# A change to a kernel

A Trainium2 kernel in raw Bass. Each change is traced through the code before it is run; then its result is given, and at the end why.

## The inputs

From the reference program:

~~~python
kernel_name = 'mk_cond_resid_d2_seqx_r4_488e15'
~~~

The reference program's inputs, by name, type and shape:

~~~text
x: float32 [4, 512, 256]
cond_1024: float32 [4, 256]
L0_cond_base_up: float32 [256, 256]
L0_cond_base_down: float32 [256, 256]
L0_cond_ln_gamma: float32 [256]
L0_cond_ln_beta: float32 [256]
L0_cond_W1: float32 [256, 256]
L0_cond_bias1: float32 [256]
L0_cond_W2: float32 [256, 8192]
L0_cond_bias2: float32 [8192]
L1_cond_Wx: float32 [256, 256]
L1_cond_Wh: float32 [256, 256]
L1_cond_b: float32 [256]
~~~

## The kernel

This version passes the check below. Parts that the changes do not touch are left out, as marked.

~~~python
from contextlib import ExitStack
import concourse.bass as bass
from concourse import mybir
F32 = mybir.dt.float32
BF16 = mybir.dt.bfloat16
ALU = mybir.AluOpType
ACT = mybir.ActivationFunctionType
AX = mybir.AxisListType
P = 128
RANK = 8
LN_EPS = 1e-5
TS = 16
PAIR = 2 * TS
NPART = 3
def adaptive_lowrank_then_recurrence(nc, x, cond, base_up, base_down, ln_gamma, ln_beta, W1, bias1, W2,
                                     bias2, Wx, Wh, b_rnn, out):
    B, T, D = x.shape
    K2 = D // P
    NTYPE = 4
    A1, B1, A2, B2 = range(NTYPE)
    Q = B * RANK
# ... lines 22 to 32 stand in the diff
    assert B * PAIR == P
    assert Q == 32 and K2 == 2 and D == 256 and T == 512 and NCH == 4
    with ExitStack() as ctx:
        def sb(name, shape, dt=F32):
            return ctx.enter_context(nc.sbuf_tensor(name, shape, dt))
        def sem(name):
            return ctx.enter_context(nc.semaphore(name))
        bank = [ctx.enter_context(nc.psum_tensor(f"bank{i}", [P, 512], F32)) for i in range(8)]
        cond_sb = sb("cond_sb", [B, D])
        gamma_sb = sb("gamma_sb", [B, D])
# ... lines 43 to 49 stand in the diff
        down_sb = sb("down_sb", [P, K2, D])
        wx_sb = sb("wx_sb", [P, K2, D])
        wh_sb = sb("wh_sb", [P, K2, D])
        b_rows = sb("b_rows", [NPART, D])
        zeros = sb("zeros", [P, P])
        ident = sb("ident", [P, P])
# ... lines 56 to 62 stand in the diff
        std = sb("std", [B, 1])
        rstd = sb("rstd", [B, 1])
        cn = sb("cn", [B, D])
        eps_sb = sb("eps_sb", [B, 1])
        cT = sb("cT", [P, K2, B])
# ... lines 68 to 79 stand in the diff
        xT = sb("xT", [P, K2, B, T])
        u_sb = sb("u_sb", [P, B, P])
        v_sb = sb("v_sb", [Q, 2, B, HQ])
        mid0 = sb("mid0", [P, K2, B, P])
        mid_fill = sb("mid_fill", [P, K2, P])
        x2T = sb("x2T", [P, K2, T * B])
        whp = [sb(f"whp{i}", [P, K2, D], BF16) for i in range(NPART)]
        wxp = [sb(f"wxp{i}", [P, K2, D], BF16) for i in range(NPART)]
        wres = sb("wres", [P, 2, K2, D])
        b_part = sb("b_part", [NPART, 2, D], BF16)
        b_res = sb("b_res", [NPART, 2, D])
        b3 = sb("b3", [NPART, NPART, D])
        b3h = sb("b3h", [P, D], BF16)
        xp = [sb(f"xp{i}", [P, K2, TC], BF16) for i in range(NPART)]
        x_res = sb("x_res", [P, K2, TC])
        h_ring = w2_sb[:, :, A2:].rearrange("p k j n -> p k (j n)")[:, :, 0:RING * W].rearrange(
# ... lines 96 to 99 left out
        y_sb = sb("y_sb", [P, K2, B, PAIR])
        o_sb = sb("o_sb", [P, D])
# ... lines 102 to 105 left out
        ld_gb = sem("ld_gb")
        ld_w1 = sem("ld_w1")
        ld_bias2 = sem("ld_bias2")
# ... lines 109 to 119 stand in the diff
        std_ready = sem("std_ready")
        cn_ready = sem("cn_ready")
        condT_ready = sem("condT_ready")
# ... lines 123 to 127 left out
        tr_ready = sem("tr_ready")
        tr_moved = sem("tr_moved")
        upT_psum = sem("upT_psum")
# ... lines 131 to 136 stand in the diff
        b1T_ready = sem("b1T_ready")
        u_psum = sem("u_psum")
        u_ready = sem("u_ready")
        v_psum = sem("v_psum")
        v_ready = sem("v_ready")
        mid_psum = sem("mid_psum")
        mid_ready = sem("mid_ready")
        up_psum = sem("up_psum")
        x2_first = sem("x2_first")
        x2_rest = sem("x2_rest")
        a2m_ready = sem("a2m_ready")
        b1m_ready = sem("b1m_ready")
        low_psum = sem("low_psum")
        low_moved = sem("low_moved")
        rows_psum = sem("rows_psum")
        rows_moved = sem("rows_moved")
        fmid_psum = sem("fmid_psum")
        fmid_ready = sem("fmid_ready")
        fup_psum = sem("fup_psum")
        x2_fill = sem("x2_fill")
# ... lines 157 to 169 left out
        yT_ready = sem("yT_ready")
        o_ready = sem("o_ready")
# ... lines 172 to 199 stand in the diff
            for pair in range(NPAIR):
                body(pair, pair == 0, pair == NPAIR - 1)
        @block.sync
        def _(sp):
            w2v = W2.rearrange("(k p) (j n) -> k p j n", p=P, j=NTYPE)
            def load_x(n):
# ... lines 206 to 215 stand in the diff
            sp.dma_start(wx_sb[:], Wx.rearrange("(k p) n -> p k n", p=P)).then_inc(ld_rnn, 16)
            sp.dma_start(wh_sb[:], Wh.rearrange("(k p) n -> p k n", p=P)).then_inc(ld_rnn, 16)
# ... lines 218 to 220 left out
            def write_pair(done_pair):
                sp.wait_ge(o_ready, done_pair + 1)
                for b in range(B):
                    sp.dma_start(out[b, bass.ds(done_pair * PAIR, PAIR), :],
                                 o_sb[PAIR * b:PAIR * (b + 1), :]).then_inc(out_done, 16)
            def output(pair, first, last):
                if not first:
                    write_pair(pair - 1)
                if last:
                    write_pair(pair)
            over_pairs(output)
            sp.wait_ge(out_done, 16 * B * NPAIR)
        @block.gpsimd
        def _(pool):
            nc.gpsimd.memset(zeros[:], 0.0).then_inc(pool_step, 1)
            nc.gpsimd.memset(ones[:], 1.0).then_inc(const_ready, 1)
            nc.gpsimd.memset(b3h[:], 0.0).then_inc(pool_step, 1)
            nc.gpsimd.memset(eps_sb[:], LN_EPS).then_inc(const_ready, 1)
            pool.wait_ge(pool_step, 2)
            nc.gpsimd.affine_select(out=ident[:], in_=zeros[:], compare_op=ALU.not_equal, fill=1.0, base=0,
                                    pattern=[[-1, P]], channel_multiplier=1).then_inc(const_ready, 1)
            nc.gpsimd.affine_select(out=sel3[:].rearrange("p q r -> p (q r)"), in_=zeros[:],
                                    compare_op=ALU.not_equal, fill=1.0, base=0,
# ... lines 244 to 251 stand in the diff
                ins.then_inc(pool_step, 1)
                pool.wait_ge(pool_step, count[0])
            def parts(src, dst):
                then_wait(nc.gpsimd.tensor_copy(dst[0][:], src[:]))
                then_wait(nc.gpsimd.tensor_tensor(wres[:, 0], src[:], dst[0][:], ALU.subtract))
                then_wait(nc.gpsimd.tensor_copy(dst[1][:], wres[:, 0]))
                then_wait(nc.gpsimd.tensor_tensor(wres[:, 1], wres[:, 0], dst[1][:], ALU.subtract))
                return nc.gpsimd.tensor_copy(dst[2][:], wres[:, 1])
# ... lines 260 to 267 left out
            row = ident[0:NPART, 0:NPART]
            then_wait(nc.gpsimd.tensor_scalar(b3[:, 0], b_part[:, 0], row[:, 0:1], None, ALU.mult))
            then_wait(nc.gpsimd.tensor_scalar(b3[:, 1], b_part[:, 1], row[:, 1:2], None, ALU.mult))
            then_wait(nc.gpsimd.tensor_scalar(b3[:, 2], b_res[:, 1], row[:, 2:3], None, ALU.mult))
            then_wait(nc.gpsimd.tensor_tensor(b3[:, 0], b3[:, 0], b3[:, 1], ALU.add))
            nc.gpsimd.tensor_tensor(b3h[0:NPART], b3[:, 0], b3[:, 2], ALU.add).then_inc(bp_ready, 1)
            pool.wait_ge(ld_rnn, 32)
# ... lines 275 to 294 stand in the diff
            for m in range(K2):
                nc.scalar.copy(h_start[:, m, 0:B], bank[7][:, B * m:B * (m + 1)]).then_inc(h_ready, 1)
            for k in range(K2):
                act.wait_ge(tr_ready, k + 1)
                nc.scalar.copy(xT[:, k, :, 0:P], bank[6 - k][:].rearrange("p (b t) -> p b t", b=B)).then_inc(
                    tr_moved, 1)
            act.wait_ge(hpre_ready, 1)
            act.wait_ge(ld_w1, 32)
            for m in range(K2):
                nc.scalar.activation(gT[:, m, :], bank[7][:, 32 + B * m:32 + B * (m + 1)], ACT.Gelu,
# ... lines 305 to 316 stand in the diff
                nc.scalar.copy(xp[0][:], x2T[:, :, bass.ds(col0, TC)]).then_inc(xp1_ready, 1)
            def x_part2(tile_no):
                act.wait_ge(xr_ready, tile_no + 1)
                nc.scalar.copy(xp[1][:], x_res[:]).then_inc(xp2_ready, 1)
            act.wait_ge(x2_first, K2)
            x_part1(0)
            x_part2(0)
            def move_rows(done_pair):
                act.wait_ge(yT_ready, K2 * (done_pair + 1))
# ... lines 326 to 337 stand in the diff
                for s in range(PAIR):
                    tile, i = 2 * pair + s // TS, s % TS
                    for m in range(K2):
                        act.wait_ge(z_ready, 2 * PAIR * pair + 2 * s + m + 1)
                        zt = zbank(s // TS, s % 2, m)[:, B * (s % TS // 2):B * (s % TS // 2 + 1)]
                        nc.scalar.activation(h_ring[:, m, slot(pair, s), 0:B], zt, ACT.Tanh).then_inc(h_ready, 1)
                    if not (last and s >= TS):
                        if i == 0:
                            if tile + 1 in REST:
                                act.wait_ge(x2_rest, REST[tile + 1])
                            if (tile + 1) % (P // TS) == 0:
                                act.wait_ge(x2_fill, B * K2 * ((tile + 1) // (P // TS)))
                            if tile > 2:
                                act.wait_ge(y_ready, tile - 2)
                            x_part1((PAIR * pair + TS * (s // TS + 1)) * B)
                        if i == 1:
# ... lines 354 to 362 stand in the diff
            over_pairs(states)
        @block.vector
        def _(dve):
            steps = [0]
            def then_wait(ins):
                steps[0] += 1
                ins.then_inc(dve_step, 1)
# ... lines 370 to 375 left out
            then_wait(nc.vector.tensor_scalar(cn[:], cond_sb[:], mv[:, 0:1], rstd[:], ALU.subtract, ALU.mult))
            dve.wait_ge(ld_gb, 32)
            then_wait(nc.vector.tensor_tensor(cn[:], cn[:], gamma_sb[:], ALU.mult))
            nc.vector.tensor_tensor(cn[:], cn[:], beta_sb[:], ALU.add).then_inc(cn_ready, 1)
            dve.wait_ge(const_ready, 4)
            nc.vector.tensor_reduce(rmask[:], sel3[:].rearrange("p q r -> p r q"), AX.X, ALU.add)
            then_wait(nc.vector.tensor_reduce(bmask[:], sel3[:].rearrange("p (j b) r -> p b j r", b=B), AX.XY,
                                              ALU.add))
            dve.wait_ge(cT_psum, 1)
            nc.vector.tensor_copy(cT[:].rearrange("p k b -> p (k b)"),
# ... lines 386 to 410 stand in the diff
                                        bank[6][0:Q, B * HQ * h:B * HQ * (h + 1)].rearrange("p (b t) -> p b t", b=B),
                                        bmask[0:Q].unsqueeze(2).broadcast_to([Q, B, HQ]), ALU.mult).then_inc(
                                            v_ready, 1)
            def make_x2(n, t0, t1):
# ... lines 415 to 421 stand in the diff
            def x_res1(tile_no, col0):
                dve.wait_ge(xp1_ready, tile_no + 1)
                nc.vector.tensor_tensor(x_res[:], x2T[:, :, bass.ds(col0, TC)], xp[0][:],
                                        ALU.subtract).then_inc(xr_ready, 1)
            def x_part3(tile_no):
                dve.wait_ge(xp2_ready, tile_no + 1)
                nc.vector.tensor_tensor(xp[2][:], x_res[:], xp[1][:], ALU.subtract).then_inc(xp3_ready, 1)
            dve.wait_ge(x2_first, K2)
            x_res1(0, 0)
            x_part3(0)
            def output_sum(p, col0, in_pair):
                if p == 0 and not (isinstance(in_pair, int) and in_pair == 0):
                    dve.wait_ge(yT_ready, K2 * in_pair)
                for k in range(K2):
                    last = nc.vector.tensor_tensor(
                        y_sb[:, k, :, TS * p:TS * (p + 1)],
                        x2T[:, k, bass.ds(col0, TC)].rearrange("p (t b) -> p b t", b=B),
# ... lines 439 to 474 stand in the diff
                    q = s % 2
                    tile, i = 2 * pair + s // TS, s % TS
                    for k in range(K2):
                        dve.wait_ge(h_ready, 2 * PAIR * pair + 2 * s + k + 1)
# ... lines 479 to 481 left out
                    for k in range(K2):
                        dve.wait_ge(r_ready, 2 * PAIR * pair + 2 * s + k + 1)
                        nc.vector.tensor_tensor(l_ring[:, k, q, 0:B], r_ring[:, k, q, 0:B], r_hi[:, k, q, 0:B],
                                                ALU.subtract).then_inc(l_ready, 1)
                    if not (last and s >= TS):
                        if i == 1:
                            x_res1(tile + 1, (PAIR * pair + TS * (s // TS + 1)) * B)
                        if i == 2:
                            x_part3(tile + 1)
                    if s == SUMS and not first:
                        output_sum(1, (PAIR * pair - TS) * B, pair - 1)
                    if s == TS + SUMS:
# ... lines 494 to 505 stand in the diff
            over_pairs(residues)
        @block.tensor
        def _(pe):
            zeros_h = zeros[:].bitcast(BF16)
            pe.wait_ge(pool_step, 1)
            for _ in range(WARM):
                nc.tensor.matmul(bank[0][:, 0:D], zeros_h[:, 0:P], zeros_h[:, 0:D], start=True, stop=True)
            pe.wait_ge(const_ready, 4)
            pe.wait_ge(ld_cond, 16)
            for k in range(K2):
# ... lines 516 to 524 stand in the diff
                for b in range(B):
                    last = nc.tensor.transpose(bank[6 - k][:, P * b:P * (b + 1)], x_sb[:, b, 0, P * k:P * (k + 1)],
                                               ident[:])
                last.then_inc(tr_ready, 1)
            def base_down_product(m, k):
                pe.wait_ge(tr_moved, k + 1)
                nc.tensor.matmul(columns(bank[4 + m][:]), down_sb[:, k, P * m:P * (m + 1)], xT[:, k, :, 0:P],
                                 start=(k == 0), stop=False, skip_group_check=True)
# ... lines 533 to 550 stand in the diff
                                 mid0[:, k].rearrange("p b t -> p (b t)"), start=(k == 0), stop=False,
                                 skip_group_check=True)
            def v_product(h, k):
                last = nc.tensor.matmul(columns(bank[6][0:Q, B * HQ * h:B * HQ * (h + 1)]), b1T[:, k],
                                        mid0[:, k, :, HQ * h:HQ * (h + 1)], start=(k == 0), stop=(k == K2 - 1))
                if k == K2 - 1:
# ... lines 557 to 570 stand in the diff
                last = nc.tensor.transpose(bank[7][:, 16 + B * k:16 + B * (k + 1)], cn[:, P * k:P * (k + 1)],
                                           ident[0:B, 0:B])
            last.then_inc(cT_psum, 1)
            pe.wait_ge(ld_down, 16)
            base_down_product(0, 0)
            pe.wait_ge(ld_w1, 32)
            pe.wait_ge(cT_ready, 1)
            for m in range(K2):
                for k in range(K2):
# ... lines 580 to 628 stand in the diff
                if halves[0] == 0 and pairs[0] == (0, 0):
                    nc.tensor.matmul(zb, b3h[:, P * m:P * (m + 1)], ones[:], start=True, stop=False,
                                     skip_group_check=True)
                for k in halves:
                    for w, v in pairs:
# ... lines 634 to 639 stand in the diff
                    if not (isinstance(done_pair, int) and done_pair == 0):
# ... lines 641 to 688 stand in the diff
                last.then_inc(rows_psum, 1)
            def recurrence(pair, first, last):
                for s in range(PAIR):
                    p, q = s // TS, s % 2
                    tile, i = 2 * pair + p, s % TS
                    col0 = B * (s % TS // 2)
                    done = 2 * PAIR * pair + 2 * s
                    def product(part, k, m, rhs, stop=False):
                        n = B if stop else W
                        return nc.tensor.matmul(zbank(p, q, m)[:, col0:col0 + n], whp[part][:, k, P * m:P * (m + 1)],
                                                rhs[:, 0:n],
                                                start=False, stop=stop, skip_group_check=True)
                    for k in range(K2):
                        pe.wait_ge(h_ready, done + k + 1)
# ... lines 703 to 705 left out
                    pe.wait_ge(r_ready, done + 1)
# ... lines 707 to 709 left out
                    pe.wait_ge(r_ready, done + 2)
                    for part in range(2):
                        product(part, 1, 0, r_hi[:, 1, q, :])
                    pe.wait_ge(l_ready, done + 1)
                    product(0, 0, 0, l_ring[:, 0, q, :])
                    pe.wait_ge(l_ready, done + 2)
                    product(0, 1, 0, l_ring[:, 1, q, :], stop=True).then_inc(z_ready, 1)
                    for part in range(2):
                        product(part, 1, 1, r_hi[:, 1, q, :])
                    product(0, 0, 1, l_ring[:, 0, q, :])
# ... lines 720 to 745 stand in the diff
            pe.wait_ge(wxp_ready, 1)
            pe.wait_ge(bp_ready, 1)
            for arrived, pairs in ((xp1_ready, PAIRS6[0:3]), (xp2_ready, PAIRS6[3:5]), (xp3_ready, PAIRS6[5:6])):
                pe.wait_ge(arrived, 1)
                for q in range(2):
                    for m in range(K2):
                        input_products(0, q, m, range(K2), pairs)
# ... lines 753 to 773 left out
~~~

## The check

Each version is built for the chip and then run in the instruction-level simulator with its race detector on. The run must end, and the outputs must be finite and agree with the reference within bounds. A version can fail by a data race, a semaphore race, a deadlock, NaN or inf, wrong values, a read of memory that it has not written, or a refusal by the build. The simulator fills memory that was never written with NaN and refuses most reads of bytes that still belong to an earlier tile.

## Change 1, to the kernel above

~~~diff
--- before.py
+++ after.py
@@ -22,11 +22,13 @@
     WCOL = D * RANK
     CH = 512
     NCH = WCOL // CH
+    NPC = NCH // 2
     NTT = T // P
     NTILE = T // TS
     NPAIR = NTILE // 2
     RING = 2 * PAIR
     TC = TS * B
+    DC = CH // RANK
     W = 52
     HQ = P // 2
     WARM = 16
@@ -43,7 +45,7 @@
         beta_sb = sb("beta_sb", [B, D])
         w1_sb = sb("w1_sb", [P, K2, D])
         bias1_sb = sb("bias1_sb", [P, K2])
-        bias2_sb = sb("bias2_sb", [NTYPE, WCOL])
+        bias2_sb = sb("bias2_sb", [2 * NTYPE, NPC, CH])
         w2_sb = sb("w2_sb", [P, K2, NTYPE, WCOL])
         x_sb = sb("x_sb", [P, B, NTT, D])
         up_sb = sb("up_sb", [P, K2, D])
@@ -56,7 +58,7 @@
         sel3 = sb("sel3", [P, P // RANK, RANK])
         rmask = sb("rmask", [P, RANK])
         bmask = sb("bmask", [P, B])
-        quadrant = sb("quadrant", [NTYPE, NTYPE, Q])
+        quadrant = sb("quadrant", [2 * NTYPE, 2 * NTYPE, Q])
         ones = sb("ones", [P, TC // 2], BF16)
         stats = sb("stats", [B, 6])
         mv = sb("mv", [B, 2])
@@ -68,12 +70,11 @@
         gT = sb("gT", [P, K2, B])
         gRep = sb("gRep", [P, K2, B, RANK])
         wmul = sb("wmul", [P, 2, CH])
-        fac = sb("fac", [P, D])
+        fac = [sb(f"fac{h}", [P, NPC, 2, DC]) for h in range(2)]
         a2T = sb("a2T", [P, K2, Q])
         b1T = sb("b1T", [P, K2, Q])
-        facm = sb("facm", [P, B, D])
-        b1m = sb("b1m", [Q, B, D])
-        b2s = sb("b2s", [P, D])
+        a2m = sb("a2m", [P, B, D])
+        b1m = sb("b1m", [P, B, D])
         upT = sb("upT", [P, K2, D])
         wd = sb("wd", [P, B, K2, D])
         wu = sb("wu", [P, B, K2, D])
@@ -109,11 +110,12 @@
         ld_x = [sem(f"ld_x{n}") for n in range(NTT)]
         ld_down = sem("ld_down")
         ld_up = sem("ld_up")
-        ld_w2 = [[[sem(f"ld_w2_{h}_{c}_{k}") for k in range(K2)] for c in range(NCH)] for h in range(2)]
+        ld_w2 = [[[sem(f"ld_w2_{h}_{c}_{k}") for k in range(K2)] for c in range(NPC)] for h in range(2)]
         ld_b = sem("ld_b")
         ld_rnn = sem("ld_rnn")
         const_ready = sem("const_ready")
         pool_step = sem("pool_step")
+        zeroed = sem("zeroed")
         dve_step = sem("dve_step")
         quadrant_ready = sem("quadrant_ready")
         var_ready = sem("var_ready")
@@ -131,6 +133,10 @@
         upT_ready = sem("upT_ready")
         w_ready = [sem(f"w_ready{h}") for h in range(2)]
         fac_ready = [sem(f"fac_ready{h}") for h in range(2)]
+        a2_ready = sem("a2_ready")
+        b2_ready = sem("b2_ready")
+        a1_ready = sem("a1_ready")
+        b1_ready = sem("b1_ready")
         a2T_psum = sem("a2T_psum")
         a2T_ready = sem("a2T_ready")
         b1T_psum = sem("b1T_psum")
@@ -172,28 +178,42 @@
         out_done = sem("out_done")
         block = ctx.enter_context(nc.Block())
         HALVES = ((A2, B2), (A1, B1))
+        ROWS0, ROWS1 = slice(0, Q), slice(2 * Q, 3 * Q)
+        ODD0, ODD1 = slice(Q, 2 * Q), slice(3 * Q, 4 * Q)
+        def factor(h, rows):
+            return fac[h][rows].rearrange("p c e n -> p (c e n)")
         def slot(pair, s):
             return (PAIR * pair + s) % RING
         def state_before(pair, s, k):
             return h_start[:, k] if pair == 0 and s == 0 else h_ring[:, k, slot(pair, s - 1)]
         def state_hi_before(pair, s, k):
             return h_start_hi[:, k] if pair == 0 and s == 0 else h_hi[:, k, slot(pair, s - 1)]
-        SUMS, TURN, ROWS, PREFETCH = 3, 4, 5, 8
-        LOW, UNIT, ROWS_STEP = 1, 3, 12
+        SUMS, TURN, ROWS = 3, 4, 5
+        FILL, NJ, TURN_ROWS = 10, 5, 12
+        FIRST_J = 2
         NUNIT = B * (NTT - 1)
-        REST = {2: 2, 4: 5, 6: 6}
-        def unit_of(tile):
-            return 1 + (tile - UNIT) // B, (tile - UNIT) % B
-        def is_unit(tile):
-            return UNIT <= tile < UNIT + NUNIT
+        NMAKE = B * 8
+        NFILL = NMAKE + 4 * (NUNIT - B)
+        MOVE = (4, 5, 8, 9, 10)
+        REST = {2: 2, 4: 4, 6: 6}
+        INPUTS = (11, 11, 0, 11, 10, 9)
+        LOW_DOWN, LOW_UP, MID, UP = range(4)
+        def job(tile, j):
+            n = NJ * tile + j - FIRST_J
+            if not 0 <= n < NFILL:
+                return None
+            if n < NMAKE:
+                b, w = n // 8, n % 8
+                return (LOW_DOWN, LOW_UP, MID, UP)[w // 2], b, w % 2
+            return (MID, UP)[(n - NMAKE) % 4 // 2], B + (n - NMAKE) // 4, (n - NMAKE) % 2
+        def unit_of(u):
+            return 1 + u // B, u % B
+        def last_unit(u):
+            return B * K2 * (u // B + 1)
         def zbank(p, q, m):
             return bank[4 * p + 2 * q + m]
-        def low_out(tile, s):
-            return bank[4 * (1 - tile % 2) + 1 + s % 3][:, P:P + D]
-        def fmid_out(tile, m):
-            return bank[4 * (1 - tile % 2) + 1 + m][:, P:2 * P]
-        def fup_out(tile, n):
-            return bank[4 * (1 - tile % 2) + 3 - 2 * n][:, P:2 * P]
+        def job_out(tile, j):
+            return bank[4 * (1 - tile % 2) + 1 + j % 3][:, P:P + D]
         def rows_out(tile):
             return bank[4 * (1 - tile % 2) + 3][:, 2 * P:4 * P]
         def over_pairs(body):
@@ -206,10 +226,11 @@
                 sp.dma_start(x_sb[:, :, n], x[:, P * n:P * (n + 1)].rearrange("b p d -> p b d")).then_inc(ld_x[n], 16)
             def load_w2(h):
                 j = min(HALVES[h])
-                for c in range(NCH):
+                for c in range(NPC):
                     for k in range(K2):
-                        sp.dma_start(w2_sb[:, k, j:j + 2, CH * c:CH * (c + 1)],
-                                     w2v[k, :, j:j + 2, CH * c:CH * (c + 1)]).then_inc(ld_w2[h][c][k], 16)
+                        sp.dma_start(w2_sb[:, k, j:j + 2, 2 * CH * c:2 * CH * (c + 1)],
+                                     w2v[k, :, j:j + 2, 2 * CH * c:2 * CH * (c + 1)]).then_inc(ld_w2[h][c][k], 16)
+            sp.dma_start(w1_sb[:], W1.rearrange("(k p) n -> p k n", p=P)).then_inc(ld_w1, 16)
             load_x(0)
             sp.dma_start(down_sb[:], base_down.rearrange("(k p) n -> p k n", p=P)).then_inc(ld_down, 16)
             load_w2(0)
@@ -244,8 +265,12 @@
                                     pattern=[[-RANK, P // RANK], [-1, RANK]],
                                     channel_multiplier=1).then_inc(const_ready, 1)
             pool.wait_ge(const_ready, 4)
-            nc.gpsimd.tensor_copy(quadrant[:], ident[0:NTYPE, 0:NTYPE].unsqueeze(2).broadcast_to(
-                [NTYPE, NTYPE, Q])).then_inc(quadrant_ready, 1)
+            nc.gpsimd.tensor_copy(quadrant[:], ident[0:2 * NTYPE, 0:2 * NTYPE].unsqueeze(2).broadcast_to(
+                [2 * NTYPE, 2 * NTYPE, Q])).then_inc(quadrant_ready, 1)
+            for h in range(2):
+                nc.gpsimd.memset(fac[h][:], 0.0).then_inc(zeroed, 1)
+            nc.gpsimd.memset(a2m[:], 0.0).then_inc(zeroed, 1)
+            nc.gpsimd.memset(b1m[:], 0.0).then_inc(zeroed, 1)
             count = [2]
             def then_wait(ins):
                 count[0] += 1
@@ -275,20 +300,24 @@
             parts(wx_sb, wxp).then_inc(wxp_ready, 1)
             pool.wait_ge(wxp_ready, 1)
             parts(wh_sb, whp).then_inc(whp_ready, 1)
-            pool.wait_ge(w_ready[0], NCH)
+            pool.wait_ge(w_ready[0], NPC)
             nc.gpsimd.memset(h_ring[:, :, :, B:W], 0.0).then_inc(pad_ready, 1)
         @block.scalar
         def _(act):
             act.dma_start(cond_sb[:], cond).then_inc(ld_cond, 16)
-            act.dma_start(bias2_sb[:], bias2.rearrange("(j n) -> j n", j=NTYPE)).then_inc(ld_bias2, 16)
-            act.dma_start(w1_sb[:], W1.rearrange("(k p) n -> p k n", p=P)).then_inc(ld_w1, 16)
             act.dma_start(gamma_sb[:], ln_gamma.partition_broadcast(B)).then_inc(ld_gb, 16)
             act.dma_start(beta_sb[:], ln_beta.partition_broadcast(B)).then_inc(ld_gb, 16)
             act.dma_start(bias1_sb[:], bias1.rearrange("(k p) -> p k", p=P),
                           allow_slow_non_contiguous=True).then_inc(ld_w1, 16)
+            for h in range(2):
+                for t in range(2):
+                    j = min(HALVES[h]) + t
+                    act.dma_start(bias2_sb[NTYPE * h + 2 * t:NTYPE * h + 2 * (t + 1)],
+                                  bias2.rearrange("(j c e n) -> j e c n", j=NTYPE, e=2, n=CH)[j]).then_inc(ld_bias2, 16)
             act.wait_ge(const_ready, 4)
             act.wait_ge(var_ready, 1)
             nc.scalar.activation(std[:], mv[:, 1:2], ACT.Sqrt, bias=eps_sb[:]).then_inc(std_ready, 1)
+            nc.scalar.preload_act_table(ACT.Gelu)
             act.dma_start(up_sb[:], base_up.rearrange("(k p) n -> p k n", p=P)).then_inc(ld_up, 16)
             act.dma_start(b_rows[:], b_rnn.partition_broadcast(NPART)).then_inc(ld_b, 16)
             act.wait_ge(condT_ready, 1)
@@ -305,12 +334,19 @@
                                      bias=bias1_sb[:, m:m + 1]).then_inc(g_ready, 1)
             act.wait_ge(upT_psum, 1)
             nc.scalar.copy(upT[:].rearrange("p k n -> p (k n)"), bank[6][:]).then_inc(upT_ready, 1)
+            act.wait_ge(fac_ready[0], NPC)
+            act.wait_ge(zeroed, 4)
+            nc.scalar.copy(fac[0][ROWS1, :, 1], fac[0][ODD1, :, 0]).then_inc(b2_ready, 1)
             act.wait_ge(a2T_psum, 1)
             nc.scalar.copy(a2T[:].rearrange("p k q -> p (k q)"), bank[7][:, 64:64 + K2 * Q]).then_inc(a2T_ready, 1)
+            for b in range(B):
+                nc.scalar.mul(a2m[ROWS1, b], factor(0, ROWS0), bmask[ROWS0, b:b + 1]).then_inc(a2m_ready, 1)
             for m in range(K2):
                 act.wait_ge(mid_psum, m + 1)
                 nc.scalar.activation(mid0[:, m].rearrange("p b t -> p (b t)"), bank[4 + m][:], ACT.Gelu).then_inc(
                     mid_ready, 1)
+            act.wait_ge(fac_ready[1], NPC)
+            nc.scalar.copy(fac[1][ROWS0, :, 1], fac[1][ODD0, :, 0]).then_inc(a1_ready, 1)
             act.wait_ge(b1T_psum, 1)
             nc.scalar.copy(b1T[:].rearrange("p k q -> p (k q)"), bank[7][:, 128:128 + K2 * Q]).then_inc(b1T_ready, 1)
             def x_part1(col0):
@@ -326,12 +362,14 @@
                 if not (isinstance(done_pair, int) and done_pair == 0):
                     act.wait_ge(out_done, 16 * B * done_pair)
                 nc.scalar.copy(o_sb[:], zbank(1, 0, 0)[:, D:2 * D]).then_inc(o_ready, 1)
-            def fill_mid(tile, m):
-                act.wait_ge(fmid_psum, K2 * (tile - UNIT) + m + 1)
-                nc.scalar.activation(mid_fill[:, m], fmid_out(tile, m), ACT.Gelu).then_inc(fmid_ready, 1)
+            def mask_b1(b):
+                nc.scalar.mul(b1m[ROWS0, b], factor(1, ROWS1), bmask[ROWS1, b:b + 1]).then_inc(b1m_ready, 1)
+            def fill_mid(tile, j, u, m):
+                act.wait_ge(fmid_psum, K2 * u + m + 1)
+                nc.scalar.activation(mid_fill[:, m], job_out(tile, j)[:, 0:P], ACT.Gelu).then_inc(fmid_ready, 1)
             def fill_rows(tile):
-                n, b = unit_of(tile + 1)
-                act.wait_ge(rows_psum, tile + 1 - UNIT + 1)
+                n, b = unit_of(tile)
+                act.wait_ge(rows_psum, tile + 1)
                 nc.scalar.copy(xT[:, :, b, P * n:P * (n + 1)],
                                rows_out(tile).rearrange("p (k t) -> p k t", k=K2)).then_inc(rows_moved, 1)
             def states(pair, first, last):
@@ -354,9 +392,11 @@
                             x_part2(tile + 1)
                     if s == ROWS and not first:
                         move_rows(pair - 1)
-                    if is_unit(tile) and i in (2, 3):
-                        fill_mid(tile, i - 2)
-                    if is_unit(tile + 1) and i == ROWS_STEP:
+                    if tile == 0 and 2 <= i < 2 + B:
+                        mask_b1(i - 2)
+                    if i < FILL and i % 2 == 1 and (made := job(tile, i // 2)) and made[0] == MID:
+                        fill_mid(tile, i // 2, made[1], made[2])
+                    if tile < NUNIT and i == TURN_ROWS:
                         fill_rows(tile)
                 if last:
                     move_rows(pair)
@@ -386,25 +426,24 @@
                                   bank[7][:, 16:16 + K2 * B]).then_inc(cT_ready, 1)
             dve.wait_ge(g_ready, 2)
             nc.vector.tensor_copy(gRep[:], gT[:].unsqueeze(3).broadcast_to([P, K2, B, RANK])).then_inc(grep_ready, 1)
-            DC = CH // RANK
             def keep_rank(h, c):
-                rows = slice(Q * min(HALVES[h]), Q * min(HALVES[h]) + 2 * Q)
                 dve.wait_ge(w_ready[h], c + 1)
-                tmp = wmul[rows, c % 2].rearrange("p (d r) -> p d r", r=RANK)
+                tmp = wmul[:, c].rearrange("p (d r) -> p d r", r=RANK)
                 then_wait(nc.vector.tensor_tensor(
-                    tmp, bank[c][rows, :].rearrange("p (d r) -> p d r", r=RANK),
-                    rmask[rows].unsqueeze(1).broadcast_to([2 * Q, DC, RANK]), ALU.mult))
-                nc.vector.tensor_reduce(fac[rows, DC * c:DC * (c + 1)], tmp, AX.X, ALU.add).then_inc(fac_ready[h], 1)
+                    tmp, bank[NPC * h + c][:].rearrange("p (d r) -> p d r", r=RANK),
+                    rmask[:].unsqueeze(1).broadcast_to([P, DC, RANK]), ALU.mult))
+                nc.vector.tensor_reduce(fac[h][:, c, 0], tmp, AX.X, ALU.add).then_inc(fac_ready[h], 1)
                 dve.wait_ge(fac_ready[h], c + 1)
-            for c in range(NCH):
+            dve.wait_ge(zeroed, 4)
+            for c in range(NPC):
                 keep_rank(0, c)
-            keep_rank(1, 0)
+            nc.vector.tensor_copy(fac[0][ROWS0, :, 1], fac[0][ODD0, :, 0]).then_inc(a2_ready, 1)
             dve.wait_ge(u_psum, 1)
-            rows = slice(Q * B2, Q * (B2 + 1))
-            nc.vector.tensor_tensor(u_sb[rows], bank[6][rows, :].rearrange("p (b t) -> p b t", b=B),
-                                    bmask[rows].unsqueeze(2).broadcast_to([Q, B, P]), ALU.mult).then_inc(u_ready, 1)
-            for c in range(1, NCH):
+            nc.vector.tensor_tensor(u_sb[ROWS1], bank[6][ROWS1, :].rearrange("p (b t) -> p b t", b=B),
+                                    bmask[ROWS1].unsqueeze(2).broadcast_to([Q, B, P]), ALU.mult).then_inc(u_ready, 1)
+            for c in range(NPC):
                 keep_rank(1, c)
+            nc.vector.tensor_copy(fac[1][ROWS1, :, 1], fac[1][ODD1, :, 0]).then_inc(b1_ready, 1)
             def mask_v(h):
                 dve.wait_ge(v_psum, h + 1)
                 nc.vector.tensor_tensor(v_sb[:, h],
@@ -415,7 +454,8 @@
                 return nc.vector.scalar_tensor_tensor(
                     out=x2T[:, n].rearrange("p (t b) -> p b t", b=B)[:, :, t0:t1], in0=xT[:, n, :, t0:t1], scalar=2.0,
                     in1=bank[4 + n][:].rearrange("p (b t) -> p b t", b=B)[:, :, t0:t1], op0=ALU.mult, op1=ALU.add)
-            mask_v(0)
+            for h in range(2):
+                mask_v(h)
             for n in range(K2):
                 dve.wait_ge(up_psum, n + 1)
                 make_x2(n, 0, PAIR).then_inc(x2_first, 1)
@@ -439,36 +479,21 @@
                         h_ring[:, k, slot(in_pair, TS * p):slot(in_pair, TS * p) + TS, 0:B].rearrange("p t b -> p b t"), ALU.add)
                 last.then_inc(y_ready, 1)
             def rest_of_first_quarter(i):
-                if i in (0, 3):
-                    make_x2(i // 3, PAIR, 2 * PAIR).then_inc(x2_rest, 1)
-                if i == 4:
-                    mask_v(1)
-                if 5 <= i < 9:
-                    n, quarter = (i - 5) // 2, 2 + (i - 5) % 2
-                    dve.wait_ge(up_psum, K2 + n + 1)
+                if i in (0, 3, 4, 5, 6, 7):
+                    n, quarter = ((1, 1), (0, 1), (1, 2), (1, 3), (0, 2), (0, 3))[max(0, i - 2)]
+                    if quarter >= 2:
+                        dve.wait_ge(up_psum, K2 + n + 1)
                     make_x2(n, PAIR * quarter, PAIR * (quarter + 1)).then_inc(x2_rest, 1)
-                if i == 11:
-                    nc.vector.tensor_copy(b2s[Q * A2:Q * (A2 + 1)], fac[Q * B2:Q * (B2 + 1)]).then_inc(a2m_ready, 1)
-                if i >= 12:
-                    b = i - 12
-                    nc.vector.tensor_scalar(facm[Q * A2:Q * (A2 + 1), b], fac[Q * A2:Q * (A2 + 1)],
-                                            bmask[Q * A2:Q * (A2 + 1), b:b + 1], None, ALU.mult).then_inc(a2m_ready, 1)
-            def move_low(which, i):
-                j = i - 3
-                dve.wait_ge(low_psum, B * K2 * which + j + 1)
-                b, k = j // K2, j % K2
-                dst, base = (wd, down_sb) if which == 0 else (wu, upT)
-                nc.vector.tensor_tensor(dst[:, b, k], low_out(LOW + which, j), base[:, k], ALU.add).then_inc(
-                    low_moved, 1)
-            def mask_b1(b):
-                nc.vector.tensor_scalar(b1m[:, b], fac[Q * B1:Q * (B1 + 1)], bmask[Q * B1:Q * (B1 + 1), b:b + 1],
-                                        None, ALU.mult).then_inc(b1m_ready, 1)
-            def fill_x2(tile, n):
-                t, b = unit_of(tile)
-                dve.wait_ge(fup_psum, K2 * (tile - UNIT) + n + 1)
+            def move_low(tile, j, which, b, k):
+                dve.wait_ge(low_psum, 4 * b + 2 * (which - LOW_DOWN) + k + 1)
+                dst, base = (wd, down_sb) if which == LOW_DOWN else (wu, upT)
+                nc.vector.tensor_tensor(dst[:, b, k], job_out(tile, j), base[:, k], ALU.add).then_inc(low_moved, 1)
+            def fill_x2(tile, j, u, n):
+                t, b = unit_of(u)
+                dve.wait_ge(fup_psum, K2 * u + n + 1)
                 nc.vector.scalar_tensor_tensor(
                     out=x2T[:, n].rearrange("p (t b) -> p b t", b=B)[:, b, P * t:P * (t + 1)],
-                    in0=xT[:, n, b, P * t:P * (t + 1)], scalar=2.0, in1=fup_out(tile, n), op0=ALU.mult,
+                    in0=xT[:, n, b, P * t:P * (t + 1)], scalar=2.0, in1=job_out(tile, j)[:, 0:P], op0=ALU.mult,
                     op1=ALU.add).then_inc(x2_fill, 1)
             def residues(pair, first, last):
                 for s in range(PAIR):
@@ -494,12 +519,11 @@
                         output_sum(0, PAIR * pair * B, pair)
                     if tile == 0:
                         rest_of_first_quarter(i)
-                    if tile in (LOW, LOW + 1) and 3 <= i < 11:
-                        move_low(tile - LOW, i)
-                    if tile == LOW and 11 <= i < 15:
-                        mask_b1(i - 11)
-                    if is_unit(tile) and i in (6, 8):
-                        fill_x2(tile, (i - 6) // 2)
+                    if i in MOVE and (made := job(tile, MOVE.index(i))):
+                        if made[0] in (LOW_DOWN, LOW_UP):
+                            move_low(tile, MOVE.index(i), *made)
+                        if made[0] == UP:
+                            fill_x2(tile, MOVE.index(i), made[1], made[2])
                 if last:
                     dve.wait_ge(h_ready, 2 * PAIR * (pair + 1) + 2)
                     output_sum(1, (PAIR * pair + TS) * B, pair)
@@ -516,9 +540,9 @@
                 last = nc.tensor.transpose(bank[7][:, B * k:B * (k + 1)], cond_sb[:, P * k:P * (k + 1)],
                                            ident[0:B, 0:B])
             last.then_inc(condT_ready, 1)
-            def bias_product(c):
-                nc.tensor.matmul(bank[c][:], quadrant[:].rearrange("j i q -> j (i q)"),
-                                 bias2_sb[:, CH * c:CH * (c + 1)], start=True, stop=False, skip_group_check=True)
+            def bias_product(h, c):
+                nc.tensor.matmul(bank[NPC * h + c][:], quadrant[:, NTYPE * h:NTYPE * (h + 1)].rearrange("j i q -> j (i q)"),
+                                 bias2_sb[:, c], start=True, stop=False, skip_group_check=True)
             def columns(ps, b=B):
                 return ps.rearrange("p (b t) -> p b t", b=b)
             def first_transposes(k):
@@ -533,18 +557,17 @@
             def w_products(h, c):
                 for k in range(K2):
                     pe.wait_ge(ld_w2[h][c][k], 16)
-                    for j in HALVES[h]:
-                        last = nc.tensor.matmul(bank[c][Q * j:Q * (j + 1), :],
+                    for g in range(NTYPE):
+                        j, e = HALVES[h][0] + g // 2, 2 * c + g % 2
+                        last = nc.tensor.matmul(bank[NPC * h + c][Q * g:Q * (g + 1), :],
                                                 gRep[:, k].rearrange("p b r -> p (b r)"),
-                                                w2_sb[:, k, j, CH * c:CH * (c + 1)], start=False,
+                                                w2_sb[:, k, j, CH * e:CH * (e + 1)], start=False,
                                                 stop=(k == K2 - 1), skip_group_check=True)
                 last.then_inc(w_ready[h], 1)
-            def factor_transposes(j, h, col0, done):
+            def factor_transposes(h, rows, col0, done):
                 for k in range(K2):
-                    pe.wait_ge(fac_ready[h], NCH // K2 * (k + 1))
                     last = nc.tensor.transpose(bank[7][:, col0 + Q * k:col0 + Q * (k + 1)],
-                                               fac[Q * j:Q * (j + 1), P * k:P * (k + 1)],
-                                               ident[Q * j:Q * (j + 1), Q * j:Q * (j + 1)])
+                                               factor(h, rows)[:, P * k:P * (k + 1)], ident[rows, rows])
                 last.then_inc(done, 1)
             def base_up_product(n, k):
                 nc.tensor.matmul(bank[4 + n][:], upT[:, k, P * n:P * (n + 1)],
@@ -557,14 +580,14 @@
                     last.then_inc(v_psum, 1)
             def a1_product(h, n):
                 pe.wait_ge(v_ready, h + 1)
-                nc.tensor.matmul(columns(bank[4 + n][:])[:, :, HQ * h:HQ * (h + 1)], fac[Q * A1:Q * (A1 + 1), P * n:P * (n + 1)],
+                nc.tensor.matmul(columns(bank[4 + n][:])[:, :, HQ * h:HQ * (h + 1)], factor(1, ROWS0)[:, P * n:P * (n + 1)],
                                  v_sb[:, h], start=False, stop=(h == 1), skip_group_check=True).then_inc(up_psum, 1)
             pe.wait_ge(ld_x[0], 16)
             first_transposes(0)
             first_transposes(1)
-            pe.wait_ge(ld_bias2, 16)
+            pe.wait_ge(ld_bias2, 16 * NTYPE)
             pe.wait_ge(quadrant_ready, 1)
-            bias_product(0)
+            bias_product(0, 0)
             pe.wait_ge(cn_ready, 1)
             pe.wait_ge(h_ready, 2)
             for k in range(K2):
@@ -580,49 +603,50 @@
                     last = nc.tensor.matmul(bank[7][:, 32 + B * m:32 + B * (m + 1)], w1_sb[:, k, P * m:P * (m + 1)],
                                             cT[:, k, :], start=(k == 0), stop=(k == K2 - 1))
             last.then_inc(hpre_ready, 1)
-            bias_product(1)
             base_down_product(0, 1)
-            bias_product(2)
+            bias_product(0, 1)
             pe.wait_ge(grep_ready, 1)
             w_products(0, 0)
-            base_down_product(1, 0)
-            w_products(0, 1)
-            bias_product(3)
-            base_down_product(1, 1)
-            w_products(0, 2)
+            for k in range(K2):
+                base_down_product(1, k)
             pe.wait_ge(ld_up, 16)
             for i in range(K2 * K2):
                 last = nc.tensor.transpose(bank[6][:, P * i:P * (i + 1)],
                                            up_sb[:, i % K2, P * (i // K2):P * (i // K2 + 1)], ident[:])
             last.then_inc(upT_psum, 1)
-            w_products(0, 3)
-            w_products(1, 0)
-            factor_transposes(A2, 0, 64, a2T_psum)
+            w_products(0, 1)
+            bias_product(1, 0)
+            bias_product(1, 1)
+            pe.wait_ge(a2_ready, 1)
+            factor_transposes(0, ROWS0, 64, a2T_psum)
             pe.wait_ge(upT_ready, 1)
             pe.wait_ge(a2T_ready, 1)
             for k in range(K2):
-                last = nc.tensor.matmul(columns(bank[6][Q * B2:Q * (B2 + 1), :]), a2T[:, k], xT[:, k, :, 0:P],
+                last = nc.tensor.matmul(columns(bank[6][ROWS1, :]), a2T[:, k], xT[:, k, :, 0:P],
                                         start=(k == 0), stop=(k == K2 - 1))
             last.then_inc(u_psum, 1)
-            w_products(1, 1)
+            pe.wait_ge(b2_ready, 1)
             pe.wait_ge(u_ready, 1)
             for m in range(K2):
-                nc.tensor.matmul(columns(bank[4 + m][:]), fac[Q * B2:Q * (B2 + 1), P * m:P * (m + 1)],
-                                 u_sb[Q * B2:Q * (B2 + 1)], start=False, stop=True, skip_group_check=True).then_inc(
-                                     mid_psum, 1)
-            w_products(1, 2)
+                nc.tensor.matmul(columns(bank[4 + m][:]), factor(0, ROWS1)[:, P * m:P * (m + 1)], u_sb[ROWS1],
+                                 start=False, stop=True, skip_group_check=True).then_inc(mid_psum, 1)
+            w_products(1, 0)
             pe.wait_ge(mid_ready, K2)
             for k in range(K2):
                 base_up_product(0, k)
-            w_products(1, 3)
+            w_products(1, 1)
             for k in range(K2):
                 base_up_product(1, k)
-            factor_transposes(B1, 1, 128, b1T_psum)
+            pe.wait_ge(b1_ready, 1)
+            factor_transposes(1, ROWS1, 128, b1T_psum)
             pe.wait_ge(b1T_ready, 1)
-            for k in range(K2):
-                v_product(0, k)
-            for n in range(K2):
-                a1_product(0, n)
+            for h in range(2):
+                for k in range(K2):
+                    v_product(h, k)
+            pe.wait_ge(a1_ready, 1)
+            for h in range(2):
+                for n in range(K2):
+                    a1_product(h, n)
             PAIRS6 = [(0, 0), (1, 0), (2, 0), (0, 1), (1, 1), (0, 2)]
             def input_products(p, q, m, halves, pairs=PAIRS6):
                 zb = zbank(p, q, m)[:, 0:TC // 2]
@@ -634,6 +658,17 @@
                         rhs = xp[v][:, k].rearrange("p (t q b) -> p t q b", q=2, b=B)[:, :, q, :]
                         nc.tensor.matmul(zb, wxp[w][:, k, P * m:P * (m + 1)], rhs, start=False, stop=False,
                                          skip_group_check=True)
+            def input_product(p, n):
+                q, m, i = n // 26, n // 13 % K2, n % 13
+                zb = zbank(p, q, m)[:, 0:TC // 2]
+                if i == 0:
+                    nc.tensor.matmul(zb, b3h[:, P * m:P * (m + 1)], ones[:], start=True, stop=False,
+                                     skip_group_check=True)
+                else:
+                    k, (w, v) = (i - 1) // 6, PAIRS6[(i - 1) % 6]
+                    rhs = xp[v][:, k].rearrange("p (t q b) -> p t q b", q=2, b=B)[:, :, q, :]
+                    nc.tensor.matmul(zb, wxp[w][:, k, P * m:P * (m + 1)], rhs, start=False, stop=False,
+                                     skip_group_check=True)
             def output_transpose(done_pair, n):
                 if n == 0:
                     pe.wait_ge(y_ready, 2 * done_pair + 2)
@@ -641,48 +676,41 @@
                         pe.wait_ge(o_ready, done_pair)
                 nc.tensor.transpose(zbank(1, 0, 0)[:, D + P * n:D + P * (n + 1)],
                                     y_sb[:, n].rearrange("p b t -> p (b t)"), ident[:]).then_inc(yT_ready, 1)
-            def rest_of_first_quarter(i):
-                if i in (0, 1):
-                    v_product(1, i)
-                if i in (4, 5):
-                    a1_product(1, i - 4)
-            def low_product(which, i):
-                b, k = i // K2, i % K2
-                if which == 0:
-                    pe.wait_ge(a2m_ready, b + 2)
-                    left, right = facm[Q * A2:Q * (A2 + 1), b], b2s[Q * A2:Q * (A2 + 1), :]
+            def low_product(tile, j, e, which, b, k):
+                if which == LOW_DOWN:
+                    pe.wait_ge(a2m_ready, b + 1)
+                    left, right = a2m, fac[0]
                 else:
                     pe.wait_ge(b1m_ready, b + 1)
-                    left, right = b1m[:, b], fac[Q * A1:Q * (A1 + 1), :]
-                if i >= 3:
-                    pe.wait_ge(low_moved, B * K2 * which + i - 2)
-                nc.tensor.matmul(low_out(LOW + which, i), left[:, P * k:P * (k + 1)], right, start=True,
-                                 stop=True).then_inc(low_psum, 1)
-            def unit_product(tile, i):
-                t, b = unit_of(tile)
-                u, n, k = tile - UNIT, i // 2 % K2, i % K2
-                if i == 0:
+                    left, right = b1m, fac[1]
+                ins = nc.tensor.matmul(job_out(tile, j)[:, P * e:P * (e + 1)], left[:, b, P * k:P * (k + 1)],
+                                       right[:, e].rearrange("p e n -> p (e n)"), start=True, stop=True)
+                if e == 1:
+                    ins.then_inc(low_psum, 1)
+            def mid_product(tile, j, k, u, m):
+                t, b = unit_of(u)
+                if k == 0 and m == 0:
                     pe.wait_ge(rows_moved, u + 1)
-                if i == 2 and u > 0:
-                    pe.wait_ge(x2_fill, K2 * u)
-                if i == 4:
+                    if u < B:
+                        pe.wait_ge(low_moved, 4 * (b + 1))
+                    else:
+                        pe.wait_ge(x2_fill, K2 * (u - 1))
+                ins = nc.tensor.matmul(job_out(tile, j)[:, 0:P], wd[:, b, k, P * m:P * (m + 1)],
+                                       xT[:, k, b, P * t:P * (t + 1)], start=(k == 0), stop=(k == K2 - 1))
+                if k == K2 - 1:
+                    ins.then_inc(fmid_psum, 1)
+            def up_product(tile, j, k, u, n):
+                b = unit_of(u)[1]
+                if k == 0 and n == 0:
                     pe.wait_ge(fmid_ready, K2 * (u + 1))
-                if i < 4:
-                    ins = nc.tensor.matmul(fmid_out(tile, n), wd[:, b, k, P * n:P * (n + 1)],
-                                           xT[:, k, b, P * t:P * (t + 1)], start=(k == 0), stop=(k == K2 - 1))
-                    if k == K2 - 1:
-                        ins.then_inc(fmid_psum, 1)
-                else:
-                    ins = nc.tensor.matmul(fup_out(tile, n), wu[:, b, k, P * n:P * (n + 1)], mid_fill[:, k],
-                                           start=(k == 0), stop=(k == K2 - 1))
-                    if k == K2 - 1:
-                        ins.then_inc(fup_psum, 1)
+                ins = nc.tensor.matmul(job_out(tile, j)[:, 0:P], wu[:, b, k, P * n:P * (n + 1)], mid_fill[:, k],
+                                       start=(k == 0), stop=(k == K2 - 1))
+                if k == K2 - 1:
+                    ins.then_inc(fup_psum, 1)
             def turn_rows(tile):
-                n, b = unit_of(tile + 1)
+                n, b = unit_of(tile)
                 if b == 0:
                     pe.wait_ge(ld_x[n], 16)
-                if tile + 1 == UNIT:
-                    pe.wait_ge(low_moved, 2 * B * K2)
                 for k in range(K2):
                     last = nc.tensor.transpose(rows_out(tile)[:, P * k:P * (k + 1)], x_sb[:, b, n, P * k:P * (k + 1)],
                                                ident[:])
@@ -720,26 +748,25 @@
                     product(0, 1, 1, l_ring[:, 1, q, :], stop=True).then_inc(z_ready, 1)
                     if TURN <= s < TURN + K2 and not first:
                         output_transpose(pair - 1, s - TURN)
-                    if tile == 0:
-                        rest_of_first_quarter(i)
-                    if tile in (LOW, LOW + 1) and i < PREFETCH:
-                        low_product(tile - LOW, i)
-                    if is_unit(tile) and i < PREFETCH:
-                        unit_product(tile, i)
-                    if is_unit(tile + 1) and i == ROWS_STEP:
+                    if i < FILL and (made := job(tile, i // 2)):
+                        if made[0] in (LOW_DOWN, LOW_UP):
+                            low_product(tile, i // 2, i % 2, *made)
+                        if made[0] == MID:
+                            mid_product(tile, i // 2, i % 2, made[1], made[2])
+                        if made[0] == UP:
+                            up_product(tile, i // 2, i % 2, made[1], made[2])
+                    if tile < NUNIT and i == TURN_ROWS:
                         turn_rows(tile)
-                    if i >= PREFETCH and not (last and p == 1):
-                        if i == PREFETCH:
+                    if i >= FILL and not (last and p == 1):
+                        if i == FILL:
                             pe.wait_ge(xp3_ready, tile + 2)
                             if p == 0 and not first:
                                 pe.wait_ge(o_ready, pair)
                             if tile == 0:
-                                pe.wait_ge(x2_rest, 4)
-                        e = i - PREFETCH
-                        if i < ROWS_STEP or i > ROWS_STEP + 1:
-                            input_products(1 - p, e // 4, e // 2 % 2, [e % 2])
-                        if i == ROWS_STEP + 1:
-                            input_products(1 - p, 1, 0, range(K2))
+                                pe.wait_ge(x2_rest, 6)
+                        e = i - FILL
+                        for n in range(sum(INPUTS[:e]), sum(INPUTS[:e + 1])):
+                            input_product(1 - p, n)
                 if last:
                     for n in range(K2):
                         output_transpose(pair, n)
~~~

### Trace

1. Hunks in diff order.
- Constants: NPC = 4//2 = 2, DC = 512//8 = 64.
- Buffers: `bias2_sb` [8,2,512], `quadrant` [8,8,32], `fac` as two [P,2,2,64] tensors, `a2m` and `b1m` [P,B,D]; `b2s` goes.
- Semaphores: `ld_w2` per pair of chunks; `zeroed`, `a2_ready`, `b2_ready`, `a1_ready`, `b1_ready` are new.
- Schedule: `job`, `job_out`, `MOVE`, `INPUTS`, `REST`; fill work starts in tile 0.
- Sync: W2 in pieces of 1024 columns, W1 moved here. Pool: four memsets.
- ACT: bias loads, `preload_act_table`, odd-row copies, `a2m`, `mask_b1`, `fill_mid`.
- DVE: `keep_rank` on 128 partitions, both `mask_v` calls in the prologue, `move_low`, `fill_x2`.
- PE: factor products in banks 0 to 3, both v halves and both a1 halves in the prologue, job products, `input_product`.

2. Space: `bias2_sb` falls from 8 KiB to 4 KiB per partition, `fac` gains 1 KiB, `b2s` frees 1 KiB, `quadrant` gains 512 B. The total falls.

3. Factor layout. Group g of half h uses `j, e = HALVES[h][0] + g // 2, 2 * c + g % 2`. For h=0: g=0 A2 even, g=1 A2 odd, g=2 B2 even, g=3 B2 odd. Bias rows are `NTYPE * h + 2 * t + e`, the same order. Four bias DMAs give 64, matching `16 * NTYPE`. The odd copies fill index 1 of the third dim, so `(c e n)` gives columns in order. This closes.

4. Who writes `fac`, `a2m` and `b1m` before full-height reads? Pool memsets all four; DVE and ACT wait `zeroed` 4 before their writes. LOW_DOWN contracts 128 rows, and `a2m` is nonzero only in ROWS1, where `fac[0]` holds B2. LOW_UP meets `b1m` ROWS0 with A1 of `fac[1]`. PE has waited `a2_ready`, `b2_ready`, `b1_ready` and `a1_ready`. Operand pairs start at the same partition (0 or 64). This closes.

5. Prologue waits. PE needs `a2_ready` (DVE after w(0,0), w(0,1)), then `a2T_ready`, `b2_ready`, `u_ready`, then `mid_ready`, then w(1,·). ACT reaches `fac_ready[1]` only after the mid Gelus, and PE issues w(1,·) after those. No cycle here.

6. Do the two v halves collide in bank 6? PE issues `v_product(0,k)` and `v_product(1,k)` back to back. DVE `mask_v(0)` waits only `v_psum` 1 and reads bank 6 rows 0:32, columns 0:256, while v(1) may write columns 256:512 of the same rows. No wait separates them; the Trainium skill's PSUM page says a PE write and a VectorE read of one bank and quadrant at once raise a collision even on disjoint columns. Likewise `make_x2(0, 0, PAIR)` after `up_psum` 1 reads bank 4 while `a1_product(1, 0)` may write it. The bytes are disjoint, so this counts only if the check treats bank overlap as a race. It stays open as a possible fault.

7. Tile 0 jobs: n = 5*0+j-2, so j=2,3,4 give n=0,1,2 in banks 7, 5, 6. Bank 5 still holds up results for n=1. DVE reads its last quarter at i=5; PE writes bank 5 at i=6 after `l_ready` of s=6, which DVE raises after that read. Bank 4 is read at i=6,7, and PE waits `x2_rest` 6 at i=10. `REST[4]` = 4 does not by itself cover (0,2), the fifth, but that PE wait does, through `z_ready`. This closes.

8. Inputs: sums 11, 22, 22, 33, 43, 52 = 4*13, so every product is issued once. Bank +1 begins at i=11 after the move at i=9; bank +2 at i=13 after i=10; bank +3 at i=14 after the ACT row copy at i=12. This closes.

9. Rows: unit u is turned in tile u at i=12. MID of unit 0 is n=4 in tile 1, unit 4 is n=32 in tile 6, unit 11 is n=60 in tile 12. All are later than their turn.

10. The wait on `low_moved` in tile 1. `job(1, 0)`: n=3, w=3, LOW_UP, b=0, k=1. `job(1, 1)`: n=4, MID, u=0, m=0. PE runs the latter at i=2 with k=0, and meets `pe.wait_ge(low_moved, 4 * (b + 1))`, value 4.

Increments: only `move_low` makes them. n=0,1,2 are moved in tile 0 at DVE i=8,9,10, giving 3. n=3 is job 0 of tile 1, and `MOVE` = (4, 5, 8, 9, 10) moves it at DVE i=4, which is s=20.

11. Can DVE reach s=20 while PE stands at s=18? Its step begins with `dve.wait_ge(h_ready, 2 * PAIR * pair + 2 * s + k + 1)`, for s=20, k=0: 41. `h_ready` has 2 from `h_start` and 2 per tanh, so the tanhs of s=0 to 18 give 40. The 41st is the tanh of s=19, which waits `z_ready` 2*19+1 = 39. PE raises z for s=19 only in its next loop trip, after the blocked MID wait. PE has raised `z_ready` to 38. DVE may finish s=19, but no move stands at i=3.

So PE waits on DVE s=20, DVE waits on ACT s=19, and ACT waits on PE s=19. The cycle holds on every schedule.

12. Is the count for the other batches sound? Batch 1: MID n=12 is tile 2, j=4, PE i=8, and needs n=11 moved at DVE i=9; DVE i=9 needs only the tanh of i=8, already supplied, so one step ahead is permitted. Batch 2: n=20, tile 4, j=2, PE i=4, previous move i=5, likewise permitted. Batch 3: n=28, tile 6, j=0, with n=27 moved in tile 5. Only batch 0 is two steps ahead (PE i=2 against DVE i=4).

13. Could an omitted line supply the increment? The diff's only `low_moved` increment is in `move_low`, called only under `if i in MOVE`. The omitted residue lines 479 to 481 stand after the `h_ready` wait in the step, so they cannot pull the move earlier.

14. Weighing. The possible bank overlap of step 6 comes earlier in the run, but depends on timing or on how banks are checked. The cycle of steps 10 and 11 is certain. The forecast is a hang in tile 1 at i=2, with the bank conflict as the main alternative.

Verdict before the run: it deadlocks (chance of passing: 4 in 100).

### Result

The version failed with a data race.

~~~text
PsumBankConflict: PSUM bank conflict (core 0): DVE READ(bank6) and the earlier PE WRITE(bank6) both use PSUM bank 6, partitions 0-31, and nothing orders them: the earlier instruction is PE instruction #92 and engine DVE is only synchronized with PE instructions through #90.
Prior Instruction I-7136 :  PE Matmult out=[dt.float32@bank6_set+256:[[512, 32], [1, 256]]] in=[dt.float32@mid0_set+576:[[1024, 128], [128, 4], [1, 64]], dt.float32@b1T_set+32:[[64, 128], [1, 32]]] start_tensor_calc=False stop_tensor_calc=True tile_size=(128, 32) tile_position=(0, 0)  update:S[v_psum]++1
Current Instruction I-2608 : DVE TensorTensor wait:S[v_psum]>=1 out=[dt.float32@v_sb_set:[[512, 32], [1, 256]]] in=[dt.float32@bank6_set:[[512, 32], [1, 256]], dt.float32@bmask_set:[[4, 32], [1, 4], [0, 64]]] op=AluOpType.mult  update:S[v_ready]++1
~~~

## Trying a fix

Step 6: `v_psum` reached 1 at PE #90, and `mask_v(0)` reads bank 6 beside #92, `v_product(1, 1)`. `mask_v` must await both halves; `make_x2` must await the second `a1_product`. Steps 10-11 need the LOW_UP part of the `low_moved` wait moved to `up_product`.

~~~diff
--- before.py
+++ after.py
@@ -446,5 +446,5 @@
             nc.vector.tensor_copy(fac[1][ROWS1, :, 1], fac[1][ODD1, :, 0]).then_inc(b1_ready, 1)
             def mask_v(h):
-                dve.wait_ge(v_psum, h + 1)
+                dve.wait_ge(v_psum, 2)
                 nc.vector.tensor_tensor(v_sb[:, h],
                                         bank[6][0:Q, B * HQ * h:B * HQ * (h + 1)].rearrange("p (b t) -> p b t", b=B),
@@ -458,5 +458,5 @@
                 mask_v(h)
             for n in range(K2):
-                dve.wait_ge(up_psum, n + 1)
+                dve.wait_ge(up_psum, K2 + n + 1)
                 make_x2(n, 0, PAIR).then_inc(x2_first, 1)
             def x_res1(tile_no, col0):
@@ -693,5 +693,5 @@
                     pe.wait_ge(rows_moved, u + 1)
                     if u < B:
-                        pe.wait_ge(low_moved, 4 * (b + 1))
+                        pe.wait_ge(low_moved, 4 * b + 2)
                     else:
                         pe.wait_ge(x2_fill, K2 * (u - 1))
@@ -704,4 +704,6 @@
                 if k == 0 and n == 0:
                     pe.wait_ge(fmid_ready, K2 * (u + 1))
+                    if u < B:
+                        pe.wait_ge(low_moved, 4 * (b + 1))
                 ins = nc.tensor.matmul(job_out(tile, j)[:, 0:P], wu[:, b, k, P * n:P * (n + 1)], mid_fill[:, k],
                                        start=(k == 0), stop=(k == K2 - 1))
~~~

Both v products precede every wait on `v_ready`, and both a1 products precede any wait on x2, so the later DVE waits close no cycle. In tile 1, MID at i=2 needs two moves, both made in tile 0; UP at i=6 needs the fourth, made at DVE i=4. Batches 1 to 3 have their moves in time too. The remaining risk is an alias or a wait in the left-out lines, or another hidden bank overlap. A pass is likely. Chance of passing: 82 in 100.

The patched version passed the check.

The run confirms that the four edits together pass; none was run alone, and the patched version was not run on a chip. The patch cures the fault by waiting for the real last writer of each bank. It gives up the overlap of `mask_v(0)` with v half 1, and of the first `make_x2` calls with a1 half 1. The `up_psum` wait under `if quarter >= 2:` is now redundant.

## Why change 1 failed

The deciding rule is bank and quadrant, not bytes: the Trainium skill's PSUM page has disjoint columns of one bank collide too.

Before the change `v_product(1, i)` ran in the recurrence, behind `pe.wait_ge(l_ready, done + 2)`, a count that DVE raises after `mask_v(0)` in its own order. The second a1 half stood there too, at i=4 and i=5.

The rule for the count on `low_moved` is separate: a wait may ask only for moves that DVE can reach without anything that PE issues after that wait. MID reads `wd` alone, so two moves per batch suffice; `wu` is first read by UP.

A chip would be harmed where the accesses overlap: that page measures collision errors and wrong reads on disjoint columns too.

The trace in hindsight. Step 6 found the exact pair, then left it open: "this counts only if the check treats bank overlap as a race". The check names a data race, and the cited page includes disjoint columns. Step 14 then put it aside as dependent on timing or on how banks are checked. The missing order is the same on every schedule, since `v_psum` 1 says nothing of half 1, and it stands in the prologue, ahead of tile 1.

Step 7 closed bank 5 without testing the read at i=0: `make_x2(1, PAIR, 2 * PAIR)` had no printed wait covering `a1_product(1, 1)`; lines 479 to 481 of that step are left out. The `h_ready` counts needed at s=0 come from the `h_start` copies, so they do not supply it. In the patched version the prologue's wait for `up_psum` 4 covers that read, in DVE's own order. Step 5 also misplaced one product: PE issues `w_products(1, 0)` before `pe.wait_ge(mid_ready, K2)`, and only `w_products(1, 1)` after it; its finding of no cycle stands.

The cycle of steps 10 and 11 recounts correctly: `h_ready` stops at 40 and s=20 needs 41. It was never seen in a run, because the conflict came first and the patched version removed both together.

To carry over. When a change issues two matmul groups of one PSUM bank and quadrant back to back, check that the reader of the first waits for the second or holds it back, even on disjoint columns. Rank a missing order met in the prologue above a certain deadlock met later.
